# A change to a kernel

A Trainium2 kernel in Tile for eight cores. Each change is traced through the code before it is run; then its result is given, and at the end why.

## The inputs

From the reference program:

~~~python
kernel_name = 'mk_seq_postln_d1_jaxref_r4_94e149'
~~~

The reference program's inputs, by name, type and shape, before any split over the cores:

~~~text
L0_attn_x: bfloat16 [16, 1024, 256]
L0_attn_qW: bfloat16 [4, 64, 64]
L0_attn_qb: bfloat16 [4, 64]
L0_attn_kW: bfloat16 [4, 64, 64]
L0_attn_kb: bfloat16 [4, 64]
L0_attn_vW: bfloat16 [4, 64, 64]
L0_attn_vb: bfloat16 [4, 64]
L0_attn_oW: bfloat16 [4, 64, 64]
L0_attn_ob: bfloat16 [4, 64]
L0_attn_J: bfloat16 [256]
L0_ffn_router_w: bfloat16 [16, 256]
L0_ffn_correction_bias: bfloat16 [16]
L0_ffn_gate_w: bfloat16 [16, 256, 64]
L0_ffn_up_w: bfloat16 [16, 256, 64]
L0_ffn_down_w: bfloat16 [16, 64, 256]
L0_ffn_shared_gate_w: bfloat16 [512, 256]
L0_ffn_shared_up_w: bfloat16 [512, 256]
L0_ffn_shared_down_w: bfloat16 [256, 512]
~~~

## The kernel

This version passes the check below. Parts that the changes do not touch are left out, as marked.

~~~python
import math
import numpy as np
import ml_dtypes
import concourse.bass as bass
import concourse.tile as tile
from concourse import mybir
BF = mybir.dt.bfloat16
F32 = mybir.dt.float32
I32 = mybir.dt.int32
AF = mybir.ActivationFunctionType
OP = mybir.AluOpType
AX = mybir.AxisListType
T = 1024
NB = 2
D = 256
def input_shard_spec():
    return {"L0_attn_x": (("core_a", "core_b", "hbm"), None, None)}
def _constants():
    f = np.zeros((128, 128 * (1 + 8 + 8 + 16) + 128), np.float32)
    ident = np.eye(128, dtype=np.float32)
    ns = np.zeros((128, 8, 128), np.float32)
    rb = np.zeros((128, 8, 128), np.float32)
# ... lines 23 to 42 left out
MIX = [[0, 1, 2, 3], [5, 0, 3, 6], [6, 7, 0, 1], [7, 2, 5, 0]]
BSIGN = np.array([[1, 1, 1, 1], [-1, 1, -1, 1], [-1, 1, 1, -1], [-1, -1, 1, 1]], np.float32)
def kernel(tc: tile.TileContext, ins: dict, outs: list) -> None:
    nc = tc.nc
    I = {k.replace("L0_", ""): v for k, v in ins.items()}
# ... lines 48 to 54 left out
    with ExitStack() as es:
        P1 = es.enter_context(tc.sbuf_pool(name="p1", bufs=1))
        P2 = es.enter_context(tc.sbuf_pool(name="p2", bufs=2))
        PP = es.enter_context(tc.sbuf_pool(name="pp", bufs=17))
        PB = es.enter_context(tc.tile_pool(name="big", bufs=3, space=bass.MemoryType.PSUM))
        PM = es.enter_context(tc.tile_pool(name="misc", bufs=2, space=bass.MemoryType.PSUM))
        DR = es.enter_context(tc.tile_pool(name="dram", bufs=2, space=bass.MemoryType.DRAM))
        def big():
            return PB.tile([128, 2, 512], F32, name="big")
        def misc():
            return PM.tile([128, 512], F32, name="misc")
        xtok = P1.tile([128, NB, 8, D], BF, name="xtok")
        def load_x(b, hf, eng):
            eng.dma_start(
                out=xtok[:, b, 4 * hf : 4 * hf + 4, :],
                in_=x_in[b, :, :].rearrange("(p n) c -> p n c", n=8)[:, 4 * hf : 4 * hf + 4, :],
            )
        wst = {}
        for m in ("k", "q", "v"):
            wst[m] = P1.tile([128, 8, 64], BF, name="wst_" + m)
        bst = P1.tile([4, 4, 64], BF, name="bst")
        sgn = P1.tile([4, 4], F32, name="sgn")
        const = P1.tile([128, cb_np.shape[1]], BF, name="const")
        identf = P1.tile([128, 128], F32, name="identf")
        def load_w(m, hf, eng):
            eng.dma_start(
                out=wst[m][64 * hf : 64 * hf + 64, 0:4, :],
                in_=I["attn_%sW" % m][:, :, :].rearrange("w d o -> d w o"),
            )
# ... lines 84 to 100 left out
        epsc = P1.tile([128, 1], F32, name="epsc")
# ... lines 102 to 104 left out
        NSEL = const[:, o_ : o_ + 1024].rearrange("p (i m) -> p i m", i=8)
        o_ += 1024
        RBC = const[:, o_ : o_ + 1024].rearrange("p (i m) -> p i m", i=8)
        o_ += 1024
        SSEL = const[:, o_ : o_ + 128].rearrange("p (g m) -> p g m", g=4)
        o_ += 128
        SBC = const[:, o_ : o_ + 2048].rearrange("p (q g m) -> p q g m", q=4, g=4)
        wq = P1.tile([128, 2, 4, 4, 32], BF, name="wq")
        wk = P1.tile([128, 2, 4, 4, 32], BF, name="wk")
        wv = P1.tile([128, 2, 4, 64], BF, name="wv")
        nc.gpsimd.memset(wk[:], 0.0)
        nc.gpsimd.memset(wq[:], 0.0)
        bl = P1.tile([4, 2, 4, 4, 32], BF, name="bl")
        nc.vector.memset(bl[:], 0.0)
        ones4 = P1.tile([4, 128], BF, name="ones4")
        nc.vector.memset(ones4[:], 1.0)
        V = [P1.tile([128, 8, 288], BF, name="V%d" % b) for b in range(NB)]
        def build(m, dst, engs):
            nc.vector.tensor_scalar_mul(wst[m][:, 4:8, :], wst[m][:, 0:4, :], -1.0)
            n = 0
            for ci in range(4):
                h0 = 64 * (ci % 2)
                kc = ci // 2
                for co in range(4):
                    src = wst[m][h0 : h0 + 64, MIX[ci][co], :]
                    if m != "v":
                        s = src.rearrange("p (g d) -> p g d", g=4)
                        d = dst[h0 : h0 + 64, kc, :, co, 0:16]
                    else:
                        s = src
                        d = dst[h0 : h0 + 64, kc, co, :]
                    e = engs[n % len(engs)]
                    n += 1
                    if e is nc.scalar:
                        e.copy(d, s)
                    else:
                        e.tensor_copy(d, s)
# ... lines 142 to 161 left out
        bcol = P1.tile([128, 8], F32, name="bcol")
        nc.vector.tensor_copy(bcol[:], pb_[:, 0:8])
        blr = P1.tile([4, 2, 4, 64], BF, name="blr")
# ... lines 165 to 170 left out
        brow = P1.tile([128, 2, 256], F32, name="brow")
        nc.vector.tensor_copy(brow[:], pr_[:].rearrange("p (m o) -> p m o", m=2))
        xT = [P1.tile([128, 2, T], BF, name="xT%d" % b) for b in range(NB)]
        KT = [P1.tile([128, 4, T], BF, name="KT%d" % b) for b in range(NB)]
        QT = [P1.tile([128, 4, T], BF, name="QT%d" % b) for b in range(NB)]
        def xpose(b, hf, head):
            t = misc()
            tb = t[:].bitcast(BF).rearrange("p (k n) -> p k n", k=2)
            for i in range(4):
                for kc in range(2):
                    nc.tensor.transpose(
                        tb[:, kc, 128 * i : 128 * i + 128],
                        xtok[:, b, 4 * hf + i, 128 * kc : 128 * kc + 128],
                        ident,
                    )
            nc.vector.tensor_copy(xT[b][:, :, 512 * hf : 512 * hf + 512], tb)
        class Norm:
            pass
        def combo(st, i):
            g = 2 * st.gp + i // 4
            return g, "kq"[(i // 2) % 2], i % 2
        def norm_begin(b, gp, head):
            st = Norm()
            st.b, st.gp, st.head = b, gp, head
            st.qb = P1.tile([128, 8, 512], BF, name="qb")
            st.sq = P1.tile([128, 8, 512], BF, name="sq")
            return st
        def norm_proj(st, i):
            t = big()[:, 0, :] if st.head else misc()[:]
            g, m, blk = combo(st, i)
            w = wk if m == "k" else wq
            for kc in range(2):
                nc.tensor.matmul(
                    t,
                    lhsT=w[:, kc, g, :, :].rearrange("p c d -> p (c d)"),
                    rhs=xT[st.b][:, kc, 512 * blk : 512 * blk + 512],
                    start=(kc == 0),
                    stop=(kc == 1),
                )
            mi = 1 if m == "k" else 0
            col = bcol[:, 4 * mi + g : 4 * mi + g + 1]
            qv = st.qb[:, i, :]
            sv = st.sq[:, i, :]
            if st.head:
                nc.scalar.activation(qv, t, AF.Identity, bias=col)
                nc.vector.tensor_tensor(sv, qv, qv, op=OP.mult)
            else:
                nc.vector.tensor_scalar_add(qv, t, col)
                (nc.vector if st.b == 0 else nc.gpsimd).tensor_tensor(sv, qv, qv, op=OP.mult)
        def newton(y, v, iters, pool, tag, last=None):
            sh = list(v.shape)
            vh = pool.tile(sh, F32, name=tag + "_vh")
            t = pool.tile(sh, F32, name=tag + "_t")
# ... lines 224 to 232 left out
        def norm_sum(st):
            n2 = misc()
            for i in range(8):
                nc.tensor.matmul(n2[:], lhsT=NSEL[:, i, :], rhs=st.sq[:, i, :], start=(i == 0), stop=(i == 7))
            st.n2 = n2
            if st.head:
                norm_act(st)
        def norm_act(st):
            y = P1.tile([128, 512], F32, name="ny")
            st.r = P1.tile([128, 512], BF, name="nr")
            nc.scalar.activation(y[:], st.n2[:], AF.Ln, bias=epsc[:])
            nc.scalar.activation(st.r[:], y[:], AF.Exp, scale=-0.5)
        def norm_mul(st, i):
            t = big()[:, 0, :] if st.head else misc()[:]
            nc.tensor.matmul(t, lhsT=RBC[:, i, :], rhs=st.r[:], start=True, stop=True)
            g, m, blk = combo(st, i)
            dst = KT[st.b] if m == "k" else QT[st.b]
            nc.vector.tensor_tensor(dst[:, g, 512 * blk : 512 * blk + 512], st.qb[:, i, :], t, op=OP.mult)
        def vproj(b, pr):
            t = misc()
            for h in range(2):
                st = 2 * pr + h
                for kc in range(2):
                    nc.tensor.matmul(
                        t[:, 256 * h : 256 * h + 256],
                        lhsT=xT[b][:, kc, 128 * st : 128 * st + 128],
                        rhs=wv[:, kc, :, :].rearrange("p c o -> p (c o)"),
                        start=(kc == 0),
                        stop=(kc == 1),
                    )
            for h in range(2):
                st = 2 * pr + h
                nc.vector.tensor_tensor(
                    V[b][:, st, 0:272].rearrange("p (h d) -> p h d", d=17)[:, :, 0:16],
                    t[:, 256 * h : 256 * h + 256].rearrange("p (h d) -> p h d", d=16),
                    brow[:, 0, :].rearrange("p (h d) -> p h d", d=16),
                    op=OP.add,
                )
        def norm_pieces(b, gp, head):
            ps = []
            box = {}
            def beg():
                box["s"] = norm_begin(b, gp, head)
                norm_proj(box["s"], 0)
            ps.append((beg, 0.53, 0))
            for i in range(1, 8):
                ps.append((lambda i=i: norm_proj(box["s"], i), 0.53, 0 if i < 7 else 2))
            def nsum():
                norm_sum(box["s"])
                if not head:
                    acts.append(lambda: norm_act(box["s"]))
            ps.append((nsum, 1.6, 2))
            for i in range(8):
                ps.append((lambda i=i: norm_mul(box["s"], i), 0.27, 0))
            return ps
        def v_pieces(b):
            return [(lambda pr=pr: vproj(b, pr), 0.53, 0) for pr in range(4)]
        xpose(0, 0, True)
        xpose(0, 1, True)
        for p in norm_pieces(0, 0, True):
            p[0]()
        build("v", wv, [nc.gpsimd])
        early = v_pieces(0) + norm_pieces(0, 1, False)
        def proj_b1():
            return (
                [(lambda: xpose(1, 0, False), 0.6, 0), (lambda: xpose(1, 1, False), 0.6, 1)]
                + norm_pieces(1, 0, False)
                + v_pieces(1)
                + norm_pieces(1, 1, False)
            )
        wo = P1.tile([128, 4, 256], BF, name="wo")
        wg = P1.tile([128, 2, 1536], BF, name="wg")
        wu = P1.tile([128, 2, 1536], BF, name="wu")
        wd = P1.tile([128, 12, 256], BF, name="wd")
        rw = P1.tile([128, 2, 16], BF, name="rw")
        cbias = P1.tile([128, 16], F32, name="cbias")
        def late_weights():
            ps = []
            def loads():
                nc.gpsimd.memset(wo[:], 0.0)
                ost = P1.tile([16, 4, 8, 64], BF, name="ost", tag="qb")
# ... lines 314 to 330 left out
            def p0():
                box["ost"] = loads()
                sst = P1.tile([128, 3, 4, 256], BF, name="sst", tag="sq")
# ... lines 334 to 343 left out
                rst = P1.tile([16, 256], BF, name="rst")
                nc.sync.dma_start(out=rst[:], in_=I["ffn_router_w"][:, :])
                cst = P1.tile([128, 16], BF, name="cst")
                nc.sync.dma_start(
                    out=cst[:], in_=I["ffn_correction_bias"][:].unsqueeze(0).partition_broadcast(128)
                    if False
                    else bass_bcast(I["ffn_correction_bias"], 128, 16)
                )
                box.update(sst=sst, rst=rst, cst=cst)
            ps.append((p0, 0.0, 4))
            def p1():
                ost = box["ost"]
                nc.gpsimd.tensor_scalar(ost[:, :, 4:8, :], ost[:, :, 0:4, :], -1.0, 0.0, op0=OP.mult, op1=OP.add)
                for ci in range(4):
                    for co in range(4):
                        nc.gpsimd.tensor_copy(
                            wo[32 * ci : 32 * ci + 16, :, 64 * co : 64 * co + 64], ost[:, :, MIX[ci][co], :]
                        )
                nc.gpsimd.tensor_copy(cbias[:], box["cst"][:])
            ps.append((p1, 0.0, 0))
            def tr(which, half):
                sst = box["sst"]
                t = misc()
                tb = t[:].bitcast(BF)
                if which < 2:
                    dst = (wg, wu)[which]
                    for kc in range(2):
                        for i in range(2):
                            n = 2 * half + i
                            nc.tensor.transpose(
                                tb[:, 256 * kc + 128 * i : 256 * kc + 128 * i + 128],
                                sst[:, which, n, 128 * kc : 128 * kc + 128],
                                ident,
                            )
                    nc.vector.tensor_copy(
                        dst[:, :, 1024 + 256 * half : 1024 + 256 * half + 256],
                        tb[:, 0:512].rearrange("p (k n) -> p k n", k=2),
                    )
                else:
                    src = sst[:, 2].rearrange("p a c -> p (a c)").rearrange("p (n s) -> p n s", n=2)
                    for i in range(2):
                        ch = 2 * half + i
                        for n in range(2):
                            nc.tensor.transpose(
                                tb[:, 256 * i + 128 * n : 256 * i + 128 * n + 128],
                                src[:, n, 128 * ch : 128 * ch + 128],
                                ident,
                            )
                    nc.vector.tensor_scalar_mul(
                        wd[:, 8 + 2 * half : 10 + 2 * half, :],
                        tb[:, 0:512].rearrange("p (k n) -> p k n", k=2),
                        0.5,
                    )
            for which in range(3):
                for half in range(2):
                    ps.append((lambda which=which, half=half: tr(which, half), 0.35, 0))
            def rt():
                t = misc()
                tb = t[:].bitcast(BF)
                for kc in range(2):
                    nc.tensor.transpose(
                        tb[:, 16 * kc : 16 * kc + 16], box["rst"][:, 128 * kc : 128 * kc + 128], ident[0:16, 0:16]
                    )
                nc.vector.tensor_copy(rw[:], tb[:, 0:32].rearrange("p (k e) -> p k e", k=2))
            ps.append((rt, 0.2, 0))
            return ps
        def bass_bcast(h, p, n):
            a = h[:]
            return bass.AP(tensor=a.tensor, offset=a.offset, ap=[[0, p], [1, n]])
        class Blk:
            pass
        acts = []
        def flush_acts():
            while acts:
                acts.pop(0)()
        def attn_units(b, t0, TB):
            nsc = 512 // TB
            U = 8 // nsc
            B = Blk()
            B.b, B.t0, B.TB = b, t0, TB
            B.P = {}
            B.O = P2.tile([128, 4, TB], BF, name="O")
            def scores(g, u):
                tl = [big(), big()]
                for s in range(nsc):
                    sc = nsc * u + s
                    for j in range(4):
                        nc.tensor.matmul(
                            tl[j // 2][:, j % 2, s * TB : (s + 1) * TB],
                            lhsT=KT[b][32 * j : 32 * j + 32, g, 128 * sc : 128 * sc + 128],
                            rhs=QT[b][32 * j : 32 * j + 32, g, t0 : t0 + TB],
                            start=True,
                            stop=True,
                        )
                return tl
            def exps(g, u, tl):
                for k in range(2):
                    if k == 1:
                        flush_acts()
                    p = PP.tile([128, 2, 512], BF, name="P")
                    nc.scalar.activation(p[:], tl[k][:], AF.Exp, scale=0.25)
                    B.P[(g, u, k)] = p
            def burst(g, half):
                if half == 0:
                    B.av = misc()
                av = B.av
                for sc in range(4 * half, 4 * half + 4):
                    u, s = sc // nsc, sc % nsc
                    for j in range(4):
                        h = 4 * j + g
                        nc.tensor.matmul(
                            av[32 * j : 32 * j + 32, 0:TB],
                            lhsT=V[b][:, sc, 17 * h : 17 * h + 32],
                            rhs=B.P[(g, u, j // 2)][:, j % 2, s * TB : (s + 1) * TB],
                            start=(sc == 0),
                            stop=(sc == 7),
                        )
                if half == 1:
                    nc.vector.tensor_copy(B.O[:, g, :], av[:, 0:TB])
            B.units = [(g, u) for g in range(4) for u in range(U)]
            B.U = U
            B.scores, B.exps, B.burst = scores, exps, burst
            return B
        def post_pieces(B):
            b, t0, TB = B.b, B.t0, B.TB
            nq = TB // 128
            ps = []
            S = Blk()
            def sums():
                cs = misc()
                for q in range(nq):
                    for g in range(4):
# ... lines 476 to 481 left out
                        )
                S.rc = rcs[B.no % 2]
                with nc.allow_low_precision(reason="softmax denominators, used in bf16"):
                    nc.vector.reciprocal(S.rc[0 : 32 * nq, :], cs[0 : 32 * nq, 0:128])
                S.On = P1.tile([128, 4, TB], BF, name="On")
            ps.append((sums, 0.5, 1))
            def bc(gs):
                t = misc()
                for n, g in enumerate(gs):
                    for q in range(nq):
                        nc.tensor.matmul(
                            t[:, TB * n + 128 * q : TB * n + 128 * q + 128],
                            lhsT=SBC[:, q, g, :],
                            rhs=S.rc[:, :],
                            start=True,
                            stop=True,
                        )
                nc.vector.tensor_tensor(
                    S.On[:, gs[0] : gs[-1] + 1, :],
                    B.O[:, gs[0] : gs[-1] + 1, :],
                    t[:, 0 : TB * len(gs)].rearrange("p (g n) -> p g n", g=len(gs)),
                    op=OP.mult,
                )
            per = 512 // TB
            for g0 in range(0, 4, per):
                ps.append((lambda g0=g0: bc(list(range(g0, min(4, g0 + per)))), 0.3, 0 if g0 + per < 4 else 2))
            def ln_stats(y, mv, i):
                st = P2.tile([128, 6], F32, name="bst6")
                nc.vector.bn_stats(st[:], y)
                nc.vector.bn_aggr(mv[:, i, :], st[:])
            def ln_rstd(mv, n, tag):
                v = P2.tile([128, n], F32, name=tag + "v")
                y = P2.tile([128, n], F32, name=tag + "y")
                nc.vector.tensor_scalar_add(v[:], mv[:, 0:n, 1], 1e-5)
                newton(y[:], v[:], 2, P2, tag)
                return y
            def oproj(pr):
                if pr == 0:
                    S.y = P1.tile([128, nq, 256], F32, name="y1")
                    S.mv = P2.tile([128, 4, 2], F32, name="mv1")
                n = min(2, nq)
                t = misc()
                for i in range(n):
                    tt = 2 * pr + i
                    xt = (t0 // 128) + tt
                    xb = P2.tile([128, 256], F32, name="xb")
                    nc.gpsimd.tensor_tensor(xb[:], xtok[:, b, xt, :], brow[:, 1, :], op=OP.add)
                    for g in range(4):
                        nc.tensor.matmul(
                            t[:, 256 * i : 256 * i + 256],
                            lhsT=S.On[:, g, 128 * tt : 128 * tt + 128],
                            rhs=wo[:, g, :],
                            start=(g == 0),
                            stop=(g == 3),
                        )
                    nc.vector.tensor_tensor(S.y[:, tt, :], t[:, 256 * i : 256 * i + 256], xb[:], op=OP.add)
                    ln_stats(S.y[:, tt, :], S.mv, tt)
            for pr in range(max(1, nq // 2)):
                ps.append((lambda pr=pr: oproj(pr), 1.05, 0))
            def ln1():
                S.x1 = P2.tile([128, nq, 256], F32, name="x1")
                r = ln_rstd(S.mv, nq, "l1")
                for tt in range(nq):
                    nc.vector.tensor_scalar(
                        S.x1[:, tt, :], S.y[:, tt, :], S.mv[:, tt, 0:1], r[:, tt : tt + 1],
                        op0=OP.subtract, op1=OP.mult,
                    )
            ps.append((ln1, 0.0, 3))
            FB = min(256, TB)
            for f in range(TB // FB):
                ps += ffn_pieces(S, b, t0 + f * FB, f * FB // 128, FB, ln_stats, ln_rstd)
            return ps
        blk_no = [0]
        def ffn_pieces(S, b, t0, tt0, FB, ln_stats, ln_rstd):
            nt = FB // 128
            nch = 512 // FB
            F = Blk()
            ps = []
            def xt():
# ... lines 561 to 568 left out
                F.xb = P2.tile([128, 2, FB], BF, name="x1Tb")
                F.xl = P1.tile([128, 2, FB], BF, name="x1Tl")
                tv = t[:, 0 : 2 * FB].rearrange("p (k n) -> p k n", k=2)
                nc.vector.tensor_copy(F.xb[:], tv)
                nc.vector.tensor_tensor(F.xl[:], tv, F.xb[:], op=OP.subtract)
                F.h = P2.tile([128, 12, FB], BF, name="h")
            ps.append((xt, 0.6, 2))
            def router():
                n = nt
                t = misc()
                for i in range(n):
                    for z in range(4):
                        nc.tensor.matmul(
                            t[:, 16 * i : 16 * i + 16],
                            lhsT=(F.xb if z < 2 else F.xl)[:, z % 2, 128 * i : 128 * i + 128],
                            rhs=rw[:, z % 2, :],
                            start=(z == 0),
                            stop=(z == 3),
                        )
                F.rt = t
            def router_act():
                n = nt
                t = F.rt
                R = lambda nm, sh: P1.tile([128] + sh, F32, name="r_" + nm)
                G = nc.vector
                s = P2.tile([128, n, 16], F32, name="r_s")
# ... lines 595 to 644 left out
            def combine():
                n = nt
                s = F.s
                G = nc.vector
# ... lines 649 to 651 left out
                ct = P2.tile([16, FB], BF, name="ct")
                G.tensor_copy(ct[:], t2[0:16, 0:FB])
                cd = DR.tile([16, 256], BF, name="cd")
                nc.gpsimd.dma_start(out=cd[:, 0:FB], in_=ct[:])
                F.cb = P2.tile([128, 8, FB], BF, name="cb")
                a = cd[:, 0:FB]
                for e1 in range(2):
# ... lines 659 to 663 left out
                    )
            def chunk_pe(c0):
                t = big()
                for half, w in ((0, wg), (1, wu)):
                    for i in range(nch):
                        c = c0 + i
                        for kc in range(2):
                            nc.tensor.matmul(
                                t[:, half, FB * i : FB * i + FB],
                                lhsT=w[:, kc, 128 * c : 128 * c + 128],
                                rhs=F.xb[:, kc, :],
                                start=(kc == 0),
                                stop=(kc == 1),
                            )
                acts.append(lambda: chunk_act(c0, t))
            def chunk_act(c0, t):
                th = P2.tile([128, 512], F32, name="th")
                a = P2.tile([128, 512], F32, name="a")
                nc.scalar.activation(th[:], t[:, 0, :], AF.Tanh, scale=0.5)
                nc.vector.scalar_tensor_tensor(a[:], th[:], 1.0, t[:, 0, :], op0=OP.add, op1=OP.mult)
                hv = F.h[:, c0 : c0 + nch, :].rearrange("p c n -> p (c n)")
                nc.vector.tensor_tensor(hv, a[:], t[:, 1, :], op=OP.mult)
            def scale(c0):
                hv = F.h[:, c0 : c0 + nch, :].rearrange("p c n -> p (c n)")
                nc.gpsimd.tensor_tensor(
                    hv, hv, F.cb[:, c0 : c0 + nch, :].rearrange("p c n -> p (c n)"), op=OP.mult
                )
            order = list(range(8, 12, nch)) + list(range(0, 8, nch))
            def router_all():
                router()
                acts.append(router_act)
            ps.append((router_all, 0.3, 1))
            for n_, c0 in enumerate(order):
                ps.append((lambda c0=c0: chunk_pe(c0), 0.8, 1))
                if n_ == min(3, len(order) - 1):
                    ps.append((combine, 0.3, 0))
            for c0 in range(0, 8, nch):
                ps.append((lambda c0=c0: scale(c0), 0.0, 0 if c0 + nch < 8 else 2))
            def down(i, part):
                if i == 0 and part == 0:
                    F.y = P1.tile([128, 2, 256], F32, name="y2")
                    F.mv = P2.tile([128, 2, 2], F32, name="mv2")
                if part == 0:
                    F.dt = misc()
                t = F.dt
                ch = list(range(8, 12)) + list(range(8))
                for n in range(6 * part, 6 * part + 6):
                    nc.tensor.matmul(
                        t[:, 0:256],
                        lhsT=F.h[:, ch[n], 128 * i : 128 * i + 128],
                        rhs=wd[:, ch[n], :],
                        start=(n == 0),
                        stop=(n == 11),
                    )
                if part == 1:
                    nc.vector.tensor_tensor(F.y[:, i, :], t[:, 0:256], S.x1[:, tt0 + i, :], op=OP.add)
                    ln_stats(F.y[:, i, :], F.mv, i)
            for i in range(nt):
                for part in range(2):
                    ps.append((lambda i=i, part=part: down(i, part), 0.8, 0, part == 0))
            def fin():
                r = ln_rstd(F.mv, nt, "l2")
                o = P2.tile([128, nt, 256], BF, name="o")
                for i in range(nt):
                    nc.vector.tensor_scalar(
                        o[:, i, :], F.y[:, i, :], F.mv[:, i, 0:1], r[:, i : i + 1],
                        op0=OP.subtract, op1=OP.mult,
                    )
                every = DR.tile([128, 8, nt * 256], BF, name="every")
                with tc.collective(replica_groups=[list(range(8))], shared_outs=[every[:]], sems=1) as cc:
                    (recv,) = cc.sems
                    inc = cc.remote_dma_broadcast_einops(
                        every[:], o[:].rearrange("p n c -> p (n c)"), remote_sem=recv, repeat="R p f -> S p R f"
                    )
                    cc.wait_inc(recv, 16, acquire=[every[:]])
                dst = out[:, :, :].rearrange("(r b) (p n) c -> b p r (n c)", b=2, n=8)[b]
                nc.sync.dma_start(out=dst[:, :, 2 * t0 : 2 * t0 + 256 * nt], in_=every[:])
            ps.append((fin, 0.0, 0))
            return ps
        rcs = [P1.tile([128, 128], BF, name="rc%d" % i) for i in range(2)]
        for t_ in rcs:
            nc.gpsimd.memset(t_[:], 1.0)
        tri = P1.tile([128, 4, 4], F32, name="tri")
        nc.gpsimd.memset(tri[:], 0.0)
        for i in range(1, 4):
            nc.gpsimd.memset(tri[:, i, 0:i], 1.0)
        blocks = [(0, t0, 256) for t0 in range(0, T, 256)]
        blocks += [(1, 0, 256), (1, 256, 256), (1, 512, 256), (1, 768, 128), (1, 896, 128)]
        steps = []
        for no, (b, t0, TB) in enumerate(blocks):
            B = attn_units(b, t0, TB)
            B.no = no
            steps += [(B, g, u) for (g, u) in B.units]
        late = late_weights()
        chains = [[0, early, 0]]
        slow = [14, proj_b1(), 0]
        bursts = []
        slow_end = next(k for k, st in enumerate(steps) if st[0].b == 1) - 3
        lock = [None]
        def step_chain(ch, now):
            p = ch[1].pop(0)
            p[0]()
            ch[0] = now + p[2]
            ch[2] += 1
            lock[0] = ch if len(p) > 3 and p[3] else None
            return p[1]
        def can(ch, now):
            if not ch[1] or ch[0] > now or lock[0] not in (None, ch):
                return False
            if ch in chains:
                i = chains.index(ch)
                if i > 0 and chains[i - 1][1] and chains[i - 1][2] < ch[2] + 5:
                    return False
            return True
        def run(now, budget):
            for due, fn in list(bursts):
                if now >= due:
                    fn()
                    budget -= 0.55
                    bursts.remove((due, fn))
            for ch in list(chains):
                while can(ch, now) and (ch[1][0][1] <= budget or budget >= 1.0):
                    budget -= step_chain(ch, now)
            while chains and not chains[0][1]:
                chains.pop(0)
            return budget
        def drain(ch, now):
            while lock[0] not in (None, ch):
                step_chain(lock[0], now)
            while ch[1]:
                step_chain(ch, now)
                flush_acts()
        with tc.manual_schedule(engines={mybir.EngineType.PE, mybir.EngineType.Activation}):
            nxt = steps[0][0].scores(*steps[0][1:])
            for k, (B, g, u) in enumerate(steps):
                cur = nxt
                if k + 1 < len(steps):
                    n = steps[k + 1]
                    if n[2] == 0 and n[1] == 2 and n[0].no == 0:
                        flush_acts()
                        drain(chains[0], k)
                        chains[:] = [[k, late, 0]]
                    if n[0].b == 1 and steps[k][0].b == 0 and slow[1]:
                        flush_acts()
                        drain(slow, k)
                    nxt = n[0].scores(*n[1:])
                B.exps(g, u, cur)
                if u % (B.U // 2) == B.U // 2 - 1:
                    half = u // (B.U // 2)
                    def go(B=B, g=g, half=half):
                        B.burst(g, half)
                        if g == 3 and half == 1:
                            if late:
                                drain(chains[0], k)
                            chains.append([k + 1, post_pieces(B), 0])
                    bursts.append((k + 2, go))
                left = run(k, 1.35)
                while not late and can(slow, k) and (left > 0.3 or len(slow[1]) > 1.5 * (slow_end - k)):
                    left -= step_chain(slow, k)
            k += 1
            while bursts or any(c[1] for c in chains) or acts:
                run(k, 100.0)
                flush_acts()
                k += 1
~~~

## The check

Each version is built for the chip and then run in the instruction-level simulator with its race detector on. The run must end, and the outputs must be finite and agree with the reference within bounds. A version can fail by a data race, a semaphore race, a deadlock, NaN or inf, wrong values, a read of memory that it has not written, or a refusal by the build. The simulator fills memory that was never written with NaN and refuses most reads of bytes that still belong to an earlier tile. Tile gives a tile its slot at its first write; tiles of one tag take their slots in the order in which the code first writes them, while other ready work may be reordered; a deadlock over slots is found when the kernel is built. The race detector takes semaphore waits and drains, with what follows from them, as order. Queue order serves between TensorE's matmuls and transposes, except in the row-tile case below; on another engine it does not order a compute instruction's write after an earlier compute instruction's read, whatever the distance. It also counts as data races, when nothing orders them, two engines on one PSUM bank and 32-partition quadrant, reads included; two matmuls from different row tiles of one tiling mode into one bank and quadrant; and two Pool instructions in which different Q7 cores both read or both write the same 16 partitions, the cores being counted from each operand's start partition. A wait on an engine's compute instruction covers its earlier compute instructions. Most reads of SBUF or PSUM bytes last written under another tensor's name are refused, padding included.

## Change 1, to the kernel above

~~~diff
--- before.py
+++ after.py
@@ -55,7 +55,7 @@
     with ExitStack() as es:
         P1 = es.enter_context(tc.sbuf_pool(name="p1", bufs=1))
         P2 = es.enter_context(tc.sbuf_pool(name="p2", bufs=2))
-        PP = es.enter_context(tc.sbuf_pool(name="pp", bufs=17))
+        PP = es.enter_context(tc.sbuf_pool(name="pp", bufs=16))
         PB = es.enter_context(tc.tile_pool(name="big", bufs=3, space=bass.MemoryType.PSUM))
         PM = es.enter_context(tc.tile_pool(name="misc", bufs=2, space=bass.MemoryType.PSUM))
         DR = es.enter_context(tc.tile_pool(name="dram", bufs=2, space=bass.MemoryType.DRAM))
@@ -268,34 +268,40 @@
                     brow[:, 0, :].rearrange("p (h d) -> p h d", d=16),
                     op=OP.add,
                 )
+        class Piece:
+            def __init__(
+                self, fn, pe=0.0, misc=0, big=0, act=0.0, dve=0.0, pool=0.0, lat=0.0, sync=False, after=(), tag=None,
+                hold=False, held=False,
+            ):
+                self.__dict__.update(locals())
         def norm_pieces(b, gp, head):
             ps = []
             box = {}
             def beg():
                 box["s"] = norm_begin(b, gp, head)
                 norm_proj(box["s"], 0)
-            ps.append((beg, 0.53, 0))
+            ps.append(Piece(beg, 0.53, misc=1, dve=0.95))
             for i in range(1, 8):
-                ps.append((lambda i=i: norm_proj(box["s"], i), 0.53, 0 if i < 7 else 2))
+                ps.append(Piece(lambda i=i: norm_proj(box["s"], i), 0.53, misc=1, dve=0.6, pool=1.1 if b else 0.35))
             def nsum():
                 norm_sum(box["s"])
                 if not head:
                     acts.append(lambda: norm_act(box["s"]))
-            ps.append((nsum, 1.6, 2))
+            ps.append(Piece(nsum, 2.1, misc=1, act=3.6, sync=True))
             for i in range(8):
-                ps.append((lambda i=i: norm_mul(box["s"], i), 0.27, 0))
+                ps.append(Piece(lambda i=i: norm_mul(box["s"], i), 0.27, misc=1, dve=0.6, sync=(i == 0)))
             return ps
         def v_pieces(b):
-            return [(lambda pr=pr: vproj(b, pr), 0.53, 0) for pr in range(4)]
+            return [Piece(lambda pr=pr: vproj(b, pr), 0.53, misc=1, dve=0.7) for pr in range(4)]
         xpose(0, 0, True)
         xpose(0, 1, True)
         for p in norm_pieces(0, 0, True):
-            p[0]()
+            p.fn()
         build("v", wv, [nc.gpsimd])
         early = v_pieces(0) + norm_pieces(0, 1, False)
         def proj_b1():
             return (
-                [(lambda: xpose(1, 0, False), 0.6, 0), (lambda: xpose(1, 1, False), 0.6, 1)]
+                [Piece(lambda hf=hf: xpose(1, hf, False), 0.6, misc=1, dve=0.9) for hf in range(2)]
                 + norm_pieces(1, 0, False)
                 + v_pieces(1)
                 + norm_pieces(1, 1, False)
@@ -350,7 +356,7 @@
                     else bass_bcast(I["ffn_correction_bias"], 128, 16)
                 )
                 box.update(sst=sst, rst=rst, cst=cst)
-            ps.append((p0, 0.0, 4))
+            ps.append(Piece(p0, lat=5.0, sync=True))
             def p1():
                 ost = box["ost"]
                 nc.gpsimd.tensor_scalar(ost[:, :, 4:8, :], ost[:, :, 0:4, :], -1.0, 0.0, op0=OP.mult, op1=OP.add)
@@ -360,7 +366,7 @@
                             wo[32 * ci : 32 * ci + 16, :, 64 * co : 64 * co + 64], ost[:, :, MIX[ci][co], :]
                         )
                 nc.gpsimd.tensor_copy(cbias[:], box["cst"][:])
-            ps.append((p1, 0.0, 0))
+            ps.append(Piece(p1, sync=True))
             def tr(which, half):
                 sst = box["sst"]
                 t = misc()
@@ -396,7 +402,7 @@
                     )
             for which in range(3):
                 for half in range(2):
-                    ps.append((lambda which=which, half=half: tr(which, half), 0.35, 0))
+                    ps.append(Piece(lambda which=which, half=half: tr(which, half), 0.35, misc=1, dve=0.6))
             def rt():
                 t = misc()
                 tb = t[:].bitcast(BF)
@@ -405,7 +411,7 @@
                         tb[:, 16 * kc : 16 * kc + 16], box["rst"][:, 128 * kc : 128 * kc + 128], ident[0:16, 0:16]
                     )
                 nc.vector.tensor_copy(rw[:], tb[:, 0:32].rearrange("p (k e) -> p k e", k=2))
-            ps.append((rt, 0.2, 0))
+            ps.append(Piece(rt, 0.2, misc=1, dve=0.1))
             return ps
         def bass_bcast(h, p, n):
             a = h[:]
@@ -423,11 +429,11 @@
             B.b, B.t0, B.TB = b, t0, TB
             B.P = {}
             B.O = P2.tile([128, 4, TB], BF, name="O")
-            def scores(g, u):
-                tl = [big(), big()]
+            def scores(g, u, ks):
+                tl = {k: big() for k in ks}
                 for s in range(nsc):
                     sc = nsc * u + s
-                    for j in range(4):
+                    for j in range(2 * ks[0], 2 * ks[-1] + 2):
                         nc.tensor.matmul(
                             tl[j // 2][:, j % 2, s * TB : (s + 1) * TB],
                             lhsT=KT[b][32 * j : 32 * j + 32, g, 128 * sc : 128 * sc + 128],
@@ -437,17 +443,13 @@
                         )
                 return tl
             def exps(g, u, tl):
-                for k in range(2):
-                    if k == 1:
-                        flush_acts()
+                for k in tl:
                     p = PP.tile([128, 2, 512], BF, name="P")
                     nc.scalar.activation(p[:], tl[k][:], AF.Exp, scale=0.25)
                     B.P[(g, u, k)] = p
-            def burst(g, half):
-                if half == 0:
-                    B.av = misc()
-                av = B.av
-                for sc in range(4 * half, 4 * half + 4):
+            def burst(g):
+                av = misc()
+                for sc in range(8):
                     u, s = sc // nsc, sc % nsc
                     for j in range(4):
                         h = 4 * j + g
@@ -458,8 +460,7 @@
                             start=(sc == 0),
                             stop=(sc == 7),
                         )
-                if half == 1:
-                    nc.vector.tensor_copy(B.O[:, g, :], av[:, 0:TB])
+                nc.vector.tensor_copy(B.O[:, g, :], av[:, 0:TB])
             B.units = [(g, u) for g in range(4) for u in range(U)]
             B.U = U
             B.scores, B.exps, B.burst = scores, exps, burst
@@ -484,7 +485,7 @@
                 with nc.allow_low_precision(reason="softmax denominators, used in bf16"):
                     nc.vector.reciprocal(S.rc[0 : 32 * nq, :], cs[0 : 32 * nq, 0:128])
                 S.On = P1.tile([128, 4, TB], BF, name="On")
-            ps.append((sums, 0.5, 1))
+            ps.append(Piece(sums, 0.45 * nq / 2, misc=1, dve=0.9))
             def bc(gs):
                 t = misc()
                 for n, g in enumerate(gs):
@@ -504,7 +505,7 @@
                 )
             per = 512 // TB
             for g0 in range(0, 4, per):
-                ps.append((lambda g0=g0: bc(list(range(g0, min(4, g0 + per)))), 0.3, 0 if g0 + per < 4 else 2))
+                ps.append(Piece(lambda g0=g0: bc(list(range(g0, min(4, g0 + per)))), 0.27, misc=1, dve=0.6, sync=(g0 == 0)))
             def ln_stats(y, mv, i):
                 st = P2.tile([128, 6], F32, name="bst6")
                 nc.vector.bn_stats(st[:], y)
@@ -537,7 +538,7 @@
                     nc.vector.tensor_tensor(S.y[:, tt, :], t[:, 256 * i : 256 * i + 256], xb[:], op=OP.add)
                     ln_stats(S.y[:, tt, :], S.mv, tt)
             for pr in range(max(1, nq // 2)):
-                ps.append((lambda pr=pr: oproj(pr), 1.05, 0))
+                ps.append(Piece(lambda pr=pr: oproj(pr), 0.53 * min(2, nq), misc=1, dve=0.75 * min(2, nq), sync=(pr == 0)))
             def ln1():
                 S.x1 = P2.tile([128, nq, 256], F32, name="x1")
                 r = ln_rstd(S.mv, nq, "l1")
@@ -546,7 +547,7 @@
                         S.x1[:, tt, :], S.y[:, tt, :], S.mv[:, tt, 0:1], r[:, tt : tt + 1],
                         op0=OP.subtract, op1=OP.mult,
                     )
-            ps.append((ln1, 0.0, 3))
+            ps.append(Piece(ln1, dve=1.5, lat=2.0, sync=True))
             FB = min(256, TB)
             for f in range(TB // FB):
                 ps += ffn_pieces(S, b, t0 + f * FB, f * FB // 128, FB, ln_stats, ln_rstd)
@@ -572,7 +573,7 @@
                 nc.vector.tensor_copy(F.xb[:], tv)
                 nc.vector.tensor_tensor(F.xl[:], tv, F.xb[:], op=OP.subtract)
                 F.h = P2.tile([128, 12, FB], BF, name="h")
-            ps.append((xt, 0.6, 2))
+            ps.append(Piece(xt, 0.3 * nt, tag="xt", misc=1, dve=1.2, sync=True))
             def router():
                 n = nt
                 t = misc()
@@ -692,13 +693,13 @@
             def router_all():
                 router()
                 acts.append(router_act)
-            ps.append((router_all, 0.3, 1))
+            ps.append(Piece(router_all, 0.2, misc=1, act=0.1, dve=2.0, lat=5.0, sync=True, tag="router"))
             for n_, c0 in enumerate(order):
-                ps.append((lambda c0=c0: chunk_pe(c0), 0.8, 1))
+                ps.append(Piece(lambda c0=c0: chunk_pe(c0), 1.05, big=1, act=0.48, dve=1.2, tag="c%d" % c0, after=("xt",)))
                 if n_ == min(3, len(order) - 1):
-                    ps.append((combine, 0.3, 0))
+                    ps.append(Piece(combine, 0.2, misc=1, dve=0.33, lat=6.0, after=("router",), tag="combine"))
             for c0 in range(0, 8, nch):
-                ps.append((lambda c0=c0: scale(c0), 0.0, 0 if c0 + nch < 8 else 2))
+                ps.append(Piece(lambda c0=c0: scale(c0), pool=1.1, after=("combine", "c%d" % c0)))
             def down(i, part):
                 if i == 0 and part == 0:
                     F.y = P1.tile([128, 2, 256], F32, name="y2")
@@ -720,7 +721,7 @@
                     ln_stats(F.y[:, i, :], F.mv, i)
             for i in range(nt):
                 for part in range(2):
-                    ps.append((lambda i=i, part=part: down(i, part), 0.8, 0, part == 0))
+                    ps.append(Piece(lambda i=i, part=part: down(i, part), 0.8, misc=1, dve=0.8 * part, sync=(i + part == 0), hold=(part == 0), held=(part == 1)))
             def fin():
                 r = ln_rstd(F.mv, nt, "l2")
                 o = P2.tile([128, nt, 256], BF, name="o")
@@ -738,7 +739,7 @@
                     cc.wait_inc(recv, 16, acquire=[every[:]])
                 dst = out[:, :, :].rearrange("(r b) (p n) c -> b p r (n c)", b=2, n=8)[b]
                 nc.sync.dma_start(out=dst[:, :, 2 * t0 : 2 * t0 + 256 * nt], in_=every[:])
-            ps.append((fin, 0.0, 0))
+            ps.append(Piece(fin, sync=True))
             return ps
         rcs = [P1.tile([128, 128], BF, name="rc%d" % i) for i in range(2)]
         for t_ in rcs:
@@ -749,79 +750,180 @@
             nc.gpsimd.memset(tri[:, i, 0:i], 1.0)
         blocks = [(0, t0, 256) for t0 in range(0, T, 256)]
         blocks += [(1, 0, 256), (1, 256, 256), (1, 512, 256), (1, 768, 128), (1, 896, 128)]
-        steps = []
+        BL = []
         for no, (b, t0, TB) in enumerate(blocks):
             B = attn_units(b, t0, TB)
             B.no = no
-            steps += [(B, g, u) for (g, u) in B.units]
-        late = late_weights()
-        chains = [[0, early, 0]]
-        slow = [14, proj_b1(), 0]
-        bursts = []
-        slow_end = next(k for k, st in enumerate(steps) if st[0].b == 1) - 3
-        lock = [None]
-        def step_chain(ch, now):
-            p = ch[1].pop(0)
-            p[0]()
-            ch[0] = now + p[2]
-            ch[2] += 1
-            lock[0] = ch if len(p) > 3 and p[3] else None
-            return p[1]
-        def can(ch, now):
-            if not ch[1] or ch[0] > now or lock[0] not in (None, ch):
+            BL.append(B)
+        class Chain:
+            def __init__(self, pieces, t, kind):
+                self.q, self.n, self.done, self.tags, self.kind = list(pieces), 0, t, {}, kind
+                self.t = t
+            def ready(self):
+                p = self.q[0]
+                t = self.t
+                if p.sync:
+                    t = max(t, self.done)
+                for a in p.after:
+                    t = max(t, self.tags[a])
+                return t
+        class M:
+            t = act = dve = pool = 0.0
+            big = [0.0] * 3
+            misc = [0.0] * 2
+            mode = 0
+            lock = None
+        GAP = 0.2
+        def pe_run(cost, mode, t0=0.0):
+            M.t = max(M.t, t0) + cost + (0.11 if mode != M.mode else 0.0)
+            M.mode = mode
+            return M.t + GAP
+        def emit(ch):
+            p = ch.q.pop(0)
+            ch.n += 1
+            slot = None
+            if p.held:
+                pass
+            elif p.misc:
+                slot = (M.misc, M.misc.index(min(M.misc)))
+            elif p.big:
+                slot = (M.big, M.big.index(min(M.big)))
+            p.fn()
+            flush_acts()
+            r = ch.ready_at
+            if p.pe:
+                e = pe_run(p.pe, 0, max(r, slot[0][slot[1]] if slot else 0.0))
+            else:
+                e = r
+            if p.act:
+                M.act = max(M.act, e) + p.act
+                e = M.act + GAP
+            if p.dve:
+                M.dve = max(M.dve, e) + p.dve
+                e = M.dve + GAP
+            if p.hold:
+                M.lock = (ch, slot)
+                slot[0][slot[1]] = 1e9
+            elif p.held:
+                l = M.lock[1]
+                l[0][l[1]] = e
+                M.lock = None
+            elif slot:
+                slot[0][slot[1]] = e
+            if p.pool:
+                M.pool = max(M.pool, e) + p.pool
+                e = M.pool + GAP
+            e += p.lat
+            ch.done = max(ch.done, e)
+            if p.tag:
+                ch.tags[p.tag] = e
+        tiles = []
+        for B in BL:
+            for g, u in B.units:
+                tiles += [(B, g, u, 0), (B, g, u, 1)]
+        ends = {}
+        av_q = [(B, g) for B in BL for g in range(4)]
+        n_p = {(B.no, g): 2 * B.U for B in BL for g in range(4)}
+        early_c = Chain(early, 0.0, "early")
+        late_c = Chain(late_weights(), 0.0, "late")
+        b1_c = Chain(proj_b1(), 0.0, "b1")
+        posts = []
+        nt_ = [0]
+        held_p = [0]
+        def tile_ok(i):
+            B, g, u, k = tiles[i]
+            if B.b == 0 and g >= 2 and early_c.q:
                 return False
-            if ch in chains:
-                i = chains.index(ch)
-                if i > 0 and chains[i - 1][1] and chains[i - 1][2] < ch[2] + 5:
+            if B.b == 1 and b1_c.q:
+                return False
+            return held_p[0] < 16
+        def free(slots):
+            return sum(1 for x in slots if x <= M.t + 0.02)
+        def chain_list():
+            first = [early_c] if early_c.q else [late_c] if late_c.q else []
+            live = [c for c in posts if c.q]
+            rest = [b1_c] if not first and b1_c.q else []
+            if rest:
+                n = next((i for i in range(nt_[0], len(tiles)) if tiles[i][0].b == 1), len(tiles)) - nt_[0]
+                if sum(p.pe for p in b1_c.q) * 2.2 > n * 0.95 - 8:
+                    return first + rest + live
+            return first + live + rest
+        def chain_ok(c):
+            if c.kind == "post" and (early_c.q or late_c.q):
+                return False
+            if c.kind == "post":
+                i = posts.index(c)
+                if i > 0 and posts[i - 1].q and posts[i - 1].n < c.n + 5:
                     return False
+            p = c.q[0]
+            if p.hold and M.lock is not None:
+                return False
+            r = c.ready()
+            if r > M.t + 0.02:
+                return False
+            if p.misc and not p.held and not free(M.misc):
+                return False
+            if p.big and not free(M.big):
+                return False
+            c.ready_at = r
             return True
-        def run(now, budget):
-            for due, fn in list(bursts):
-                if now >= due:
-                    fn()
-                    budget -= 0.55
-                    bursts.remove((due, fn))
-            for ch in list(chains):
-                while can(ch, now) and (ch[1][0][1] <= budget or budget >= 1.0):
-                    budget -= step_chain(ch, now)
-            while chains and not chains[0][1]:
-                chains.pop(0)
-            return budget
-        def drain(ch, now):
-            while lock[0] not in (None, ch):
-                step_chain(lock[0], now)
-            while ch[1]:
-                step_chain(ch, now)
-                flush_acts()
+        def chunk_waits():
+            for c in posts:
+                if c.q and c.q[0].big and c.ready() <= M.t + 0.02:
+                    return True
+            return False
+        def step():
+            i = nt_[0]
+            nf = free(M.big)
+            tile_next = i < len(tiles) and tile_ok(i)
+            if tile_next and nf and M.act - M.t < (1.25 if chunk_waits() else 2.2):
+                B, g, u, k = tiles[i]
+                pair = k == 0 and nf >= 2 and held_p[0] < 15
+                ks = [0, 1] if pair else [k]
+                tl = B.scores(g, u, ks)
+                B.exps(g, u, tl)
+                e = pe_run(0.27, 1)
+                for k_ in ks:
+                    s = M.big.index(min(M.big))
+                    M.act = max(M.act, e) + 0.905
+                    M.big[s] = M.act + GAP
+                    ends[(B.no, g, u, k_)] = M.act + GAP
+                held_p[0] += len(ks)
+                nt_[0] += len(ks)
+                return True
+            wait_slot = tile_next and M.act - M.t < 1.2 and min(M.big) - M.t < 0.35
+            if wait_slot:
+                return False
+            if av_q:
+                B, g = av_q[0]
+                keys = [(B.no, g, u, k) for u in range(B.U) for k in range(2)]
+                old = [c for c in posts if c.no == B.no - 2]
+                if B.no >= 2 and (not old or (old[0].q and old[0].n < 3)):
+                    pass
+                elif all(ends.get(x, 1e9) <= M.t for x in keys) and free(M.misc):
+                    av_q.pop(0)
+                    B.burst(g)
+                    slot = M.misc.index(min(M.misc))
+                    e = pe_run(1.05 * B.TB / 256, 2)
+                    M.dve = max(M.dve, e) + 0.33
+                    M.misc[slot] = M.dve + GAP
+                    held_p[0] -= len(keys)
+                    if g == 3:
+                        posts.append(Chain(post_pieces(B), M.dve + GAP, "post"))
+                        posts[-1].no = B.no
+                    return True
+            for c in chain_list():
+                if chain_ok(c):
+                    emit(c)
+                    return True
+            return False
         with tc.manual_schedule(engines={mybir.EngineType.PE, mybir.EngineType.Activation}):
-            nxt = steps[0][0].scores(*steps[0][1:])
-            for k, (B, g, u) in enumerate(steps):
-                cur = nxt
-                if k + 1 < len(steps):
-                    n = steps[k + 1]
-                    if n[2] == 0 and n[1] == 2 and n[0].no == 0:
-                        flush_acts()
-                        drain(chains[0], k)
-                        chains[:] = [[k, late, 0]]
-                    if n[0].b == 1 and steps[k][0].b == 0 and slow[1]:
-                        flush_acts()
-                        drain(slow, k)
-                    nxt = n[0].scores(*n[1:])
-                B.exps(g, u, cur)
-                if u % (B.U // 2) == B.U // 2 - 1:
-                    half = u // (B.U // 2)
-                    def go(B=B, g=g, half=half):
-                        B.burst(g, half)
-                        if g == 3 and half == 1:
-                            if late:
-                                drain(chains[0], k)
-                            chains.append([k + 1, post_pieces(B), 0])
-                    bursts.append((k + 2, go))
-                left = run(k, 1.35)
-                while not late and can(slow, k) and (left > 0.3 or len(slow[1]) > 1.5 * (slow_end - k)):
-                    left -= step_chain(slow, k)
-            k += 1
-            while bursts or any(c[1] for c in chains) or acts:
-                run(k, 100.0)
-                flush_acts()
-                k += 1
+            idle = 0
+            while nt_[0] < len(tiles) or av_q or any(c.q for c in posts + [early_c, late_c, b1_c]):
+                if step():
+                    idle = 0
+                else:
+                    M.t += 0.05
+                    idle += 1
+                    assert idle < 4000, "schedule stuck"
+        print("model end", M.t, M.act)
~~~

### Trace

**Step 1. Hunks in order.**
- The P pool goes from 17 to 16 buffers.
- Class `Piece` replaces the tuples in norm, v, xpose, late, post and ffn. No tile shape changes.
- `scores(g, u, ks)` allocates one or two `big` tiles, and `exps` loops over those tiles.
- `burst(g)` does all eight `sc` in one `misc` tile.
- The step loop is replaced by a modelled clock: `Chain`, `M`, `emit`, `tile_ok`, `chain_ok`, `step`.
- No semaphore is written by hand, and Tile makes the waits. PE and ACT order is the emission order.

**Step 2. Scores.** With `ks=[0]`, j runs over `range(0, 2)`. With `[1]` it is 2..3, and with `[0, 1]` it is 0..3. `tl[j // 2]` therefore always exists in the dict. In one tile, j even writes bank 0 and j odd bank 1, for every `s`, so one bank of one tile sees a single 32-row tile. When the slot is reused, say j=0 and then j=2 in bank 0, the exp's read lies between, and the slot release is a semaphore wait. Row tiles do not meet in a bank. PSUM is 3×2 + 2 = 8 banks, unchanged.

**Step 3. Burst.** The matmuls use K=128 and write 32 partitions at `32 * j`. These are different column tiles in disjoint quadrants, with `start=(sc == 0)` once per quadrant. The Trainium skill's PSUM page makes `first_mm` clear bank × written quadrants, so the four groups do not clear each other. The copy to `B.O` follows all eight `sc`.

**Step 4. Are sixteen P buffers enough?** TB=256 gives nsc=2, U=4, so 8 P tiles per g. TB=128 gives 4. A pair needs `held_p[0] < 15`, so at most 14+2; a single needs `held_p[0] < 16`. The count falls only when a burst has been emitted. When a seventeenth P is written, the burst that frees a slot is already earlier in PE order, and that burst needs only earlier exps. No cycle arises here.

**Step 5. Misc slots.** Every piece allocates and finishes its reads in one call, because `emit` runs `flush_acts()` right after `p.fn()`. The exception is `down`, whose `F.dt` spans two pieces. `M.lock` admits one holder, so at most one slot is held and the other serves everything else. Slots come from a free pool, so the held slot does not block a rotation. Could a holder be stuck? A 128 chain behind a 256 chain takes the hold at n=12 with its predecessor at n≥17 and needs 18 for the second part. The predecessor's piece 17 is a `scale`, which needs no lock, so it proceeds.

**Step 6. Are values written before they are read?**
- `tile_ok` blocks b=0, g≥2 until `early_c` is empty and b=1 until `b1_c` is empty, which covers KT and QT.
- The burst has no test on V[0]. By hand: a pair at t=0 gives t=0.38, a single 0.65, vproj 1.29 and 1.82, a tile 2.2, vproj about 3.04, a tile 3.42, the fourth vproj about 4.06. The first burst needs eight exps of 0.905, so t is above 7. V[0] comes first.
- V[1] lies in `b1_c`, which is drained before any b=1 tile.
- Post chains wait for `early_c.q or late_c.q` to be empty, so `wo`, `wg`, `wd` and `rw` are written.
- `ost` and `sst` share slots with `qb` and `sq`. Early, late and b1 are strictly sequential in `chain_list`, so every earlier use is emitted first.

**Step 7. Tags.** `self.tags[a]` needs `xt`, `router`, `combine` and `c%d`. Chains pop in order and each of these precedes its reader, for nch=2 (8,10,0,2,combine,4,6) and nch=4 (8,0,4,combine). `ready_at` is set in `chain_ok` before `emit`. `posts[-1].no` is set before any later read.

**Step 8. O slots.** With two buffers, block no reuses the slot of no−2. The burst waits until that chain has n≥3. For TB=256 that is sums, bc, bc; for TB=128 the single bc is index 1. All readers of the old O have been emitted.

**Step 9. Slots across post chains.** The rule `posts[i - 1].n < c.n + 5` is kept. A 256 chain is 0 sums, 1-2 bc, 3 oproj, 4 ln1, 5 xt, 6 router, 7-10 chunks, 11 combine, 12-13 chunks, 14-17 scale, 18-21 down, 22 fin.
- x1Tl: the next chain's xt (n=5) needs the predecessor at n≥10, past router.
- x1Tb: chain i+2 at xt needs i+1 at n≥10, hence i at n≥14, past all its chunks.
- x1: here the rule alone does not suffice. Chain i+2 may reach ln1 and xt with i at 14, before i's downs read x1. Two buffers hold i and i+1. PE would then stand at i+2's transposes ahead of i's down matmuls, and that would be a cycle.

**Step 10. Is that state reached?** Full blocks last about 32 × 0.905 = 29 µs, so i+2 starts about 58 µs after i, well past a chain's latency of about 37. The tight place is chains 6, 7 and 8, with 128 blocks of about 14.5 µs.
- Measured from chain 6's start, its router is near 13, combine near 21, scales near 28, downs from near 33 to 37.
- Chain 8 starts near 30 or later, since chunk activations also use the ACT clock. Sums, bc, oproj and ln1 with `lat=2.0` and `sync=True` put its xt near 39 to 43.
- `chain_list` serves chain 6 first.

The margin is a few microseconds of modelled time, in favour of no cycle. The estimate is by hand and not exact.

**Step 11. y2 with one buffer, chains 6 and 7.** Chain 7's scales are queued on `M.pool` behind chain 6's, so its synced down is ready later and chain 6 goes first. Nothing on PE needs the inverse order, and DVE work may be reordered by Tile.

**Step 12. Left-out lines.** The bodies of `sums`, `router_act`, `combine` and `newton` are partly left out; nothing is concluded from them.

**Step 13. Weighing.** No new operand form appears, and SBUF shrinks by one P tile. The riskiest access is chain 8's write of x1 in `ln1`, against chain 6's `down` read. It is held off by `sync=True` with its latencies and by the chain order, not by an explicit slot test. The forecast is that the version passes, with a build-time deadlock as the main alternative.

Verdict before the run: it passes the check (chance of passing: 70 in 100).

### Result

The version passed the check.

## Why change 1 passed

A near version deadlocked:

~~~text
concourse.bass_interp.DeadlockException: Deadlock detected!
Tile xb_4654 (needed by I-4655, InstTensorTensor from kernel.py::529) is waiting for a slot of tag 'xb' (without tag= or offset=, a tile's tag is its name) of pool 'p2' (bufs=2); all of that tag's slots are held by xb_4414, xb_4424.
Tile O_352 (needed by I-2522, InstTensorCopy from kernel.py::463) is waiting for a slot of tag 'O' (without tag= or offset=, a tile's tag is its name) of pool 'p2' (bufs=2); all of that tag's slots are held by O_350, O_351.
[cut]
~~~

From that version to this one:

~~~diff
--- before.py
+++ after.py
@@ -868,9 +868,14 @@
             c.ready_at = r
             return True
+        def chunk_waits():
+            for c in posts:
+                if c.q and c.q[0].big and c.ready() <= M.t + 0.02:
+                    return True
+            return False
         def step():
             i = nt_[0]
             nf = free(M.big)
             tile_next = i < len(tiles) and tile_ok(i)
-            if tile_next and nf and M.act - M.t < 2.2:
+            if tile_next and nf and M.act - M.t < (1.25 if chunk_waits() else 2.2):
                 B, g, u, k = tiles[i]
                 pair = k == 0 and nf >= 2 and held_p[0] < 15
@@ -893,5 +898,8 @@
                 B, g = av_q[0]
                 keys = [(B.no, g, u, k) for u in range(B.U) for k in range(2)]
-                if all(ends.get(x, 1e9) <= M.t for x in keys) and free(M.misc):
+                old = [c for c in posts if c.no == B.no - 2]
+                if B.no >= 2 and (not old or (old[0].q and old[0].n < 3)):
+                    pass
+                elif all(ends.get(x, 1e9) <= M.t for x in keys) and free(M.misc):
                     av_q.pop(0)
                     B.burst(g)
@@ -903,4 +911,5 @@
                     if g == 3:
                         posts.append(Chain(post_pieces(B), M.dve + GAP, "post"))
+                        posts[-1].no = B.no
                     return True
             for c in chain_list():
~~~

`O` lives in pool `p2` with two buffers, so block no reuses the slot of block no−2. A slot frees only after the old block's `bc` pieces, its last readers, which need PE matmuls and a `misc` slot. `manual_schedule` fixes PE order, so a burst emitted before those pieces can close a cycle. Its `av` keeps a `misc` slot until the copy into `B.O`, that copy waits for the O slot, and two such bursts take both `misc` slots ahead of the pieces that would free O.

The near run shows the `O` part of this (the printed lines name no `misc` tile; that link is read from the code): `O_352`, needed by an `InstTensorCopy`, waits while `O_350` and `O_351` hold both slots. The block behind each id is not printed; three consecutive blocks are likely. The stalled `xb` is likely a consequence, since `xb` is freed by an add that follows `oproj`'s matmuls.

What holds now is `if B.no >= 2 and (not old or (old[0].q and old[0].n < 3))`, fed by `posts[-1].no = B.no`. The chain tested must have emitted sums, bc, bc: blocks 0 to 6 are the only ones two back from another, and all have TB=256. Bursts leave `av_q` in block order, so that chain always exists by then and `not old` never holds; the count `old[0].n < 3` does the work. It is needed because `chain_ok` keeps post chains back while early or late pieces remain, and a chain also waits for the one before it to be five pieces ahead. The slot rule comes from Tile and the message. The diff also lowers the threshold for emitting scores to 1.25 while a chunk piece waits; that changes the modelled pacing but tests no `O` slot.

On a chip. No chip run of this version is shown, and a pass in the simulator leaves that open.

The trace in hindsight. The forecast was right. Step 8 decided it: it counted the gate's three pieces for a 256 chain, the only kind the gate ever tests, though step 13 ranked `x1`, not `O`, as riskiest. Step 4 is false in "that burst needs only earlier exps": it also needs one of two `misc` slots, and its copy needs an `O` slot, the resource in the near version's message. The gate of step 8 closes that. Steps 10 and 11 rest on a hand estimate of the modelled clock; the pass settles that no slot cycle over `x1` or `y2` arose in this emitted order, not the margin of a few microseconds. Step 9's count for `x1Tb` holds for 256 chains only: chain 8 has its xt at n=4, which needs chain 7 at n≥9 and so chain 6 only at n≥13, with its last chunk (piece 13) possibly still to come, so there too the rule alone does not suffice. Step 12 named four of the left-out bodies and drew nothing from them.

To carry over. When a hand-written schedule fixes PE order, check for each rotating tile with two buffers, one per block as `O` here, whose copy-out frees a PSUM slot that the last readers of the tile two blocks back are emitted first, by a test on emission and not by modelled time alone.
